# A change to a kernel

A Trainium2 kernel in raw Bass. Each change is traced through the code before it is run; then its result is given, and at the end why.

## The inputs

The reference program's inputs, by name, type and shape:

~~~text
L0_attn_z: float32 [4, 512, 128]
L0_attn_Wqkv: float32 [128, 384]
L0_attn_Wout: float32 [128, 128]
L0_ffn_centroids: float32 [8, 128]
L0_ffn_Wp: float32 [128, 128]
L0_ffn_bp: float32 [128]
L0_ffn_W1: float32 [8, 128, 512]
L0_ffn_b1: float32 [8, 512]
L0_ffn_W2: float32 [8, 512, 128]
L0_ffn_b2: float32 [8, 128]
L1_attn_Wq: float32 [128, 128]
L1_attn_bq: float32 [128]
L1_attn_Wk: float32 [128, 8]
L1_attn_bk: float32 [8]
L1_attn_Wv: float32 [128, 8]
L1_attn_bv: float32 [8]
L1_attn_Wo: float32 [128, 128]
L1_attn_bo: float32 [128]
L1_ffn_w_gate: float32 [352, 128]
L1_ffn_w_up: float32 [352, 128]
L1_ffn_w_down: float32 [128, 352]
~~~

## The kernel

This version passes the check below. Parts that the changes do not touch are left out, as marked.

~~~python
from contextlib import ExitStack
import concourse.bass as bass
import numpy as np
from concourse import mybir
F32 = mybir.dt.float32
BF16 = mybir.dt.bfloat16
F32R = mybir.dt.float32r
I32 = mybir.dt.int32
ALU = mybir.AluOpType
ACT = mybir.ActivationFunctionType
AX = mybir.AxisListType
P = 128
B, T, D = 4, 512, 128
NB = T // P
NT = B * NB
H, DK = 16, 8
HG = 4
G = H // HG
VW = 32
E, F, FC = 8, 512, 4
I = 352
BLK = 16
TERMS = 6
SR = TERMS * DK
MR = SR
KR = 96
SCALE = float(DK) ** -0.5
NEG = -1e30
EPS_LN = 1e-5
MAX_NORM, EPS_BALL, CLIP = 0.95, 1e-7, 0.99
S_BANK = (0, 1)
ST_BANK = (2, 4)
O_BANK = 6
M_BANK = 7
S_UNITS = [(0, (0, 1, 2, 3)), (1, (0, 1)), (1, (2, 3))] + [(2, (j,)) for j in range(HG)] + [
    (3, (j,)) for j in range(HG)]
NS = len(S_UNITS)
KB_AT = {0: (0, 512), 1: (512, 384), 3: (896, 128), 2: (1024, 256)}
PW = 1280
NV = HG + 1
def attention_order(layer):
    first = [("LN", 0, 0, 0), ("NORM", 0, 0, 0), ("XT", 0, 0, 0), ("Q", 0, 0, 0)]
    first += [("QS", 0, 0, 0), ("QH", 0, 0, 0)] * layer + [("K", 0, 0, 0), ("QM", 0, 0, 0)]
    first += [("KS", 0, 0, 0), ("KH", 0, 0, 0)] * layer + [("KM", 0, 0, 0), ("SPLITQ", 0, 0, 0), ("SPLITK", 0, 0, 0)]
    first += [("V", 0, 0, 0), ("LN", 1, 0, 0), ("NORM", 1, 0, 0)] + [("LOADA", 0, g, 0) for g in range(2)]
    steps = []
    for s in range(B + 2):
        o = []
        for g in range(G):
            turned = [("QS", s + 1, 0), ("QH", s + 1, 0)] * layer, [("KS", s + 1, 0), ("KH", s + 1, 0)] * layer
            misc = {
                0: [[("MP", s - 1, 3)], [("MT", s - 1, 3), ("PV", s - 2, 3), ("VA", s - 1, 0)], [("XT", s + 1, 0)],
                    [("OT", s - 2, 3)], [("Q", s + 1, 0)], turned[0]],
                1: [[("MP", s, 0)], [("MT", s, 0), ("PV", s - 1, 0)], [("K", s + 1, 0), ("QM", s + 1, 0)], [("ONT", s - 2, 0)],
                    turned[1], [("OT", s - 1, 0), ("KM", s + 1, 0)]],
                2: [[("MP", s, 1)], [("MT", s, 1), ("PV", s - 1, 1), ("SPLITQ", s + 1, 0), ("SPLITK", s + 1, 0)], [("WO", s - 2, 0)], [("LN", s + 2, 0)],
                    [("OT", s - 1, 1)], []],
                3: [[("MP", s, 2)], [("MT", s, 2), ("PV", s - 1, 2)], [("V", s + 1, 0)], [("NORM", s + 2, 0)],
                    [("OT", s - 1, 2)], []],
            }[g]
            for v in range(NV + 1):
                if s < B:
                    o.append(("S", s, g, 2 * v))
                if v < NV and 1 <= s <= B:
                    o.append(("ST", s - 1, g, v))
                if v < NV and s < B:
                    o.append(("S", s, g, 2 * v + 1))
                o += [(n, b, k, 0) for n, b, k in misc[v] if 0 <= b < B]
            ahead = [("LOADA", s + (g + 2) // G, (g + 2) % G), ("LOADB", s - 1 + (g + 2) // G, (g + 2) % G)]
            if s == 0:
                ahead = ahead[:1] + [("LOADB", 0, g - 2)] * (g >= 2)
            o += [(n, b, k, 0) for n, b, k in ahead if b < B]
        steps.append(o)
    return first, steps
ROUTING = [("LN", "NORM"), ("XT",), ("XH", "SQ"), ("DOT", "R0"), ("R1",), ("R2", "R3"), ("R4",), ("CT", "BB")]
def experts_order(b):
    o = []
    for e in range(E):
        if b * E + e + 1 < B * E:
            o.append(("WS", b + (e + 1) // E, (e + 1) % E, 0))
        for f in range(FC):
            o.append(("H", b, e, f))
            if b or e:
                o.append(("Y", b - (e == 0), (e - 1) % E, f))
        if b + 1 < B:
            o += [(n, b + 1, 0, 0) for n in ROUTING[e] if n != "BB"]
        if e == 0 and b:
            o.append(("BB", b, 0, 0))
    if b == B - 1:
        o += [("Y", B - 1, E - 1, t) for t in range(NB)]
    return o
LONE = 6
def fp4_order():
    pairs = NB // 2
    def hidden(m):
        b, t = m // pairs, 2 * (m % pairs)
        if 2 * m < LONE:
            return [("GU", b, t, 0), ("HH", b, t, 0), ("GU", b, t + 1, 0), ("HH", b, t + 1, 0)], []
        return [("GU", b, t, 0), ("GU", b, t + 1, 0)], [("HH", b, t, 0), ("HH", b, t + 1, 0)]
    def rest(m):
        b, k = m // pairs, m % pairs
        return [("HT", b, 2 * k, 0), ("HT", b, 2 * k + 1, 0), ("DN", b, k, 0)]
    o = [("XT", 0, 0, 0), ("LN", 1, 0, 0)] + hidden(0)[0]
    for m in range(B * pairs):
        b, k = m // pairs, m % pairs
        if k == pairs - 1 and b + 1 < B:
            o.append(("XT", b + 1, 0, 0))
            if b and b + 2 < B:
                o.append(("LN", b + 2, 0, 0))
        made, read = hidden(m + 1) if m + 1 < B * pairs else ([], [])
        if k == 0 and b < 2:
            o += [(n, b + 1, 0, 0) for n in ("NORM", "QX")]
        o += made + [("QH", b, k, 0)]
        o += read
        if m > 1:
            o.append(("DA", (m - 2) // pairs, (m - 2) % pairs, 0))
        if m:
            o += rest(m - 1)
        if k == pairs - 1 and b + 2 < B:
            o += [(n, b + 2, 0, 0) for n in (("NORM", "QX") if b else ("LN",))]
    m = B * pairs - 1
    return o + rest(m) + [("DA", n // pairs, n % pairs, 0) for n in (m - 1, m)]
def merged(one, two):
    at = [((i + 0.5) / len(one), 0, i) for i in range(len(one))] + [((i + 0.5) / len(two), 1, i) for i in range(len(two))]
    return [(one, two)[w][i] for _, w, i in sorted(at)]
def network_order():
    def of(stage, steps):
        return [(stage, *step) for step in steps]
    def upto(steps, mark):
        at = steps.index(mark)
        return steps[:at], steps[at:]
    def setup(*names):
        return [("SETUP", n, 0, 0, 0) for n in names]
    (first0, steps0), (first1, steps1) = attention_order(0), attention_order(1)
    o = of("A0", first0[:1]) + setup("QKCOLS") + of("A0", first0[1:2]) + setup("CLEAR")
    before, after = upto(of("A0", first0[2:]), ("A0", "LN", 1, 0, 0))
    o += before + setup("ROWS", "COLS", "CENT", "B1", "CENTP", "CENTT", "CNORM") + after + setup("ONES", "LOAD")
    o += of("A0", steps0[0]) + merged(of("A0", steps0[1]), [("SETUP", "LOADE", e, 0, 0) for e in range(E)])
# ... lines 139 to 151 left out
    more, last = upto(experts[3], ("M", "H", 3, 3, 0))
    o += plain + merged(norm, of("A1", first1[:2])) + merged(beside + more, of("A1", first1[2:]))
    o += merged(last, of("A1", steps1[0]))
    for s in range(1, B - 1):
        o += of("A1", steps1[s])
    o += merged(of("A1", steps1[B - 1]), of("F", [(n, 0, 0, 0) for n in ("LN", "NORM", "QX")]))
    beside, rest = upto(of("F", fp4_order()), ("F", "GU", LONE // NB, LONE % NB, 0))
    return o + merged(of("A1", steps1[B] + steps1[B + 1]), beside) + rest
def network(nc, z, wqkv, wout, cent, wp, bp, w1, b1, w2, b2, wq, bq, wk, bk, wv, bv, wo, bo,
            wg, wu, wd, rope_q, rope_k, pick, out):
    ctx = ExitStack()
    with ctx:
        def sb(name, shape, dt=F32):
            return ctx.enter_context(nc.sbuf_tensor(name, shape, dt))
        def sem(name):
            return ctx.enter_context(nc.semaphore(name))
        ps = ctx.enter_context(nc.psum_tensor("ps", [P, 8, 512], F32))
        misc = ps[:, M_BANK, :]
        x = sb("x", [P, NT, D])
        xn = sb("xn", [P, NB, D])
# ... lines 172 to 201 left out
        part = sb("part", [P, 2, 3, T], BF16)
        stA = sb("stA", [KR, 2, 2 * HG, T], BF16)
        stB = sb("stB", [KR, 2, 2 * HG, T], BF16)
        fill = sb("fill", [3, T], BF16)
        mx = sb("mx", [P, 2, NB, HG])
        mrest = sb("mrest", [P, NB, HG])
        mpart = sb("mpart", [P, 2, NB, 3, HG], BF16)
        mrow = sb("mrow", [3 * HG, T], BF16)
        pT = sb("pT", [P, 2, HG, PW])
        vraw = sb("vraw", [P, 2, NB, D])
        vA = sb("vA", [P, NB, H, VW])
        oT = sb("oT", [P, T])
        rec = sb("rec", [P, NB, HG])
        on = sb("on", [P, NB, D])
        onT = sb("onT", [P, T])
# ... lines 217 to 239 left out
        comb = sb("comb", [P, 2, NB, E])
        hT = pT[:].rearrange("p s j c -> p (s j c)")[:, 0:8 * T].rearrange("p (s c) -> p s c", s=8)
        xhT, sq, xmT = q32[:, 0, :], q32[:, 1, :], q32[:, 3, :]
        w_in = sb("w_in", [P, 2, 3, D])
# ... lines 244 to 253 left out
        tmp_x = w2f[:, 8 * I:8 * I + 2 * T].rearrange("p (s c) -> p s c", s=2)
        tmp_w = pT[:, 1, 0:2, :]
        xqT = part[:].rearrange("p c k t -> p (c k t)").bitcast(F32)[:, 0:2 * T].rearrange("p (s t) -> p s t", s=2)
        hqT = vraw[:].rearrange("p s t c -> p s (t c)")[:, :, 0:3 * P].rearrange("p s (r c) -> p s r c", r=3)
        dst = nc.dram_tensor("stack_scratch", [B, 2, TERMS, D, T], BF16).ap()
        dmx = nc.dram_tensor("max_scratch", [B, G, 3, HG, T], BF16).ap()
# ... lines 260 to 263 left out
        M = {n: sem(n + "_m") for n in "xsplit wsplit xnT xh xhT sq dot roots1 roots2 r_a r_b comb ct combT bb bbd h ge y acc".split()}
        R = {n: sem(n + "_r") for n in "xs xq hb xnT gu si hh hq ht hqT dn done".split()}
# ... lines 266 to 270 left out
        ld_w1 = sem("ld_w1")
        made = sem("made")
        made_w = sem("made_w")
        dve_seq = sem("dve_seq")
# ... lines 275 to 277 left out
        def link(eng, ins):
            which, s = ("dve", dve_seq) if eng is nc.vector else ("pool", pool_seq)
            cnt[which] += 1
            ins.then_inc(s, 1)
            eng.wait_ge(s, cnt[which])
        N = {n: sem(n) for n in ("stat", "norm", "rstd", "xt")}
        both = ("xnT q k v qhi khi qrest krest qmid kmid split vraw va store "
                "sc maxd mt negm mpart mstore st ex pv oTs ot on ont onTs wo xdone").split()
        rotary = "qs ks qf kf qsum ksum kacc kparts rotq rotk bias".split()
        A = []
        for layer in range(2):
            a = {n: sem(f"{n}_{layer}") for n in both + rotary * layer}
            for n in ("loadA", "loadB", "mload"):
                a[n] = [sem(f"{n}{g}_{layer}") for g in range(G)]
            A.append(a)
        STORES = (6, 3)
        NLA = (2, 1)
        def attention_sync(sp, layer, name, b, g, u):
            a = A[layer]
            i = b * G + g
            hs = slice(g * HG, (g + 1) * HG)
            if name == "SPLITQ":
                sp.wait_ge(a["split"], b + 1 if layer else 2 * b + 1)
                sp.dma_start(dst[b, 0, 0:3].rearrange("g p t -> p g t"), part[:, 0, 0:3, :]).then_inc(a["store"], 16)
                sp.dma_start(dst[b, 0, 3:5].rearrange("g p t -> p g t"), part[:, 0, 0:2, :]).then_inc(a["store"], 16)
                sp.dma_start(dst[b, 0, 5], part[:, 0, 0, :]).then_inc(a["store"], 16)
            elif name == "SPLITK":
                if layer == 0:
                    sp.wait_ge(a["split"], 2 * b + 2)
# ... lines 307 to 309 left out
            elif name in ("LOADA", "LOADB"):
                st, ld, used, per = (stA, "loadA", "sc", NS) if name == "LOADA" else (stB, "loadB", "st", NV)
                ws = slice((g % 2) * HG, (g % 2 + 1) * HG)
                if name == "LOADA" and i == 0 and layer == 0:
                    sp.wait_ge(cleared_a, 2)
                if name == "LOADA" and g == 0:
                    sp.wait_ge(a["store"], 16 * STORES[layer] * (b + 1))
                if i >= 2:
# ... lines 318 to 323 left out
                if name == "LOADB":
                    sp.wait_ge(a["mstore"], 16 * (i + 1))
                    sp.dma_start(st[MR:MR + 3, 0, ws, :], dmx[b, g]).then_inc(a["mload"][g], 16)
            elif name == "MT":
                sp.wait_ge(a["negm"], i + 1)
                sp.dma_start(dmx[b, g].rearrange("c h t -> (c h) t"), mrow[:]).then_inc(a["mstore"], 16)
        def attention_tensor(pe, take, layer, name, b, g, u):
            a = A[layer]
            i = b * G + g
            if name == "S":
                qb, heads = S_UNITS[u]
                n = i * NS + u
                if u == 0:
                    pe.wait_ge(cleared_a, 2)
                    pe.wait_ge(a["loadA"][g], 16 * NLA[layer] * (b + 1))
                    if layer:
                        pe.wait_ge(a["kacc"], b + 1)
                if n >= 2:
                    pe.wait_ge(a["maxd"], n - 1)
                w = (qb + 1) * P
                bank = S_BANK[n % 2]
                for m, j in enumerate(heads):
                    h = (g % 2) * HG + j
                    kk = stA[:, 1, h, :] if layer == 0 else kA[:, b, :]
                    pe.matmul(ps[:, bank, m * w:(m + 1) * w], stA[:, 0, h, qb * P:w], kk[:, 0:w],
                              start=(m == 0), stop=False)
                diagonal = ps[:, bank, 0:len(heads) * w].rearrange("p (h k) -> p h k", k=w)[:, :, w - P:w]
                pe.matmul(diagonal, identb[:], mask_qk[:].unsqueeze(1).broadcast_to([P, len(heads), P]),
                          start=False, stop=True).then_inc(a["sc"], 1)
            elif name == "ST":
                n = i * NV + u
                if u == 0:
                    pe.wait_ge(a["loadB"][g], 16 * NLA[layer] * (b + 1))
                    pe.wait_ge(a["mload"][g], 16 * (b + 1))
                    pe.wait_ge(ld_fill, 16)
                if n >= 2:
                    pe.wait_ge(a["ex"], n - 1)
                base = ST_BANK[n % 2]
                todo = [(u, kb) for kb in (0, 1, 3)] if u < HG else [(j, 2) for j in range(HG)]
                for j, kb in todo:
                    h = (g % 2) * HG + j
                    at = (KB_AT[kb][0] if u < HG else j * 256)
                    w = T - kb * P
                    o = ps[:, base + at // 512, at % 512:at % 512 + w]
                    kk = stB[:, 1, h, :] if layer == 0 else kA[:, b, :]
                    pe.matmul(o, kk[:, kb * P:(kb + 1) * P], stB[:, 0, h, kb * P:T], start=(at % 512 == 0), stop=False)
                if u < HG:
                    pe.matmul(ps[:, base, 0:P], identb[:], mask_kq[:], start=False, stop=True)
                    last = pe.matmul(ps[:, base + 1, :].rearrange("p (a c) -> p a c", a=NB)[:, 0:4:3, :], identb[:],
                                     mask_kq[:].unsqueeze(1).broadcast_to([P, 2, P]), start=False, stop=True)
                else:
                    for c in range(2):
                        last = pe.matmul(ps[:, base + c, :].rearrange("p (h k) -> p h k", h=2)[:, :, 0:P], identb[:],
                                         mask_kq[:].unsqueeze(1).broadcast_to([P, 2, P]), start=False, stop=True)
                last.then_inc(a["st"], 1)
            elif name == "PV":
                pe.wait_ge(a["ex"], (i + 1) * NV)
                if i == 0 and layer == 0:
                    pe.wait_ge(made, MADE)
                pe.wait_ge(a["va"], b + 1)
                if i:
                    pe.wait_ge(a["oTs"], i)
                for kb in range(NB):
                    off, w = KB_AT[kb]
                    for j in range(HG):
                        last = pe.matmul(ps[VW * j:VW * (j + 1), O_BANK, kb * P:T],
                                         vA[:, kb, g * HG + j if layer == 0 else 0, :],
                                         pT[:, g % 2, j, off:off + w], start=(kb == 0), stop=(kb == NB - 1))
                last.then_inc(a["pv"], 1)
            elif name == "MT":
                pe.wait_ge(a["mpart"], i + 1)
                take(a["negm"], i + 1)
                for qb in range(NB):
                    last = pe.matmul(misc[0:3 * HG, qb * P:(qb + 1) * P],
                                     mpart[:, g % 2, qb].rearrange("p k j -> p (k j)"), identb[:], start=True, stop=True)
                last.then_inc(a["mt"], 1)
            elif name == "XT":
                pe.wait_ge(N["norm"], 2 * B * layer + b + 1)
                take(a["xnT"], b + 1)
                for t in range(NB):
                    last = pe.transpose(misc[:, t * P:(t + 1) * P], xn[:, t, :], ident[:])
                last.then_inc(N["xt"], 1)
            elif name in ("Q", "QS", "K", "KS"):
                if b == 0 and layer == 0:
                    pe.wait_ge(made_w, 3)
                pe.wait_ge(a["xnT"], b + 1)
                done = {"Q": ("qrest", "qf")[layer], "K": ("krest", "kf")[layer], "QS": "rotq", "KS": "rotk"}[name]
                take(a[done], b + 1)
                w = {("Q", 0): wqp[0], ("Q", 1): wqp[1], ("QS", 1): wqs, ("K", 0): wkp, ("K", 1): wkr,
                     ("KS", 1): wks}[name, layer]
                m = w.shape[1]
                pe.matmul(misc[0:m, :], w[:], xnT[:], start=True, stop=True).then_inc(a[name.lower()], 1)
            elif name == "V":
                take(a["vraw"], b + 1)
                w = wqkv_sb[:, 2 * D:3 * D] if layer == 0 else wkv1[:, 1, :]
                m = D if layer == 0 else DK
                for t in range(NB):
                    last = pe.matmul(misc[:, t * m:(t + 1) * m], xnT[:, t * P:(t + 1) * P], w, start=True, stop=True)
                last.then_inc(a["v"], 1)
            elif name == "OT":
                pe.wait_ge(a["oTs"], i + 1)
                take(a["on"], i + 1)
                for t in range(NB):
                    last = pe.transpose(misc[:, t * P:(t + 1) * P], oT[:, t * P:(t + 1) * P], ident[:])
                last.then_inc(a["ot"], 1)
            elif name == "ONT":
                pe.wait_ge(a["on"], (b + 1) * G)
                take(a["onTs"], b + 1)
                for t in range(NB):
                    last = pe.transpose(misc[:, t * P:(t + 1) * P], on[:, t, :], ident[:])
                last.then_inc(a["ont"], 1)
            elif name == "WO":
                pe.wait_ge(a["onTs"], b + 1)
                take(a["xdone"], b + 1)
# ... lines 438 to 441 left out
        def attention_scalar(act, layer, name, b, g, u):
            a = A[layer]
            i = b * G + g
            if name == "ST":
                n = i * NV + u
                if u == 0 and i >= 2:
                    act.wait_ge(a["pv"], i - 1)
                act.wait_ge(a["st"], n + 1)
                base = ST_BANK[n % 2]
                src = ps[:, base:base + 2, :]
                if u < HG:
                    dst_ = pT[:, g % 2, u, 0:1024]
                    src = src.rearrange("p a c -> p (a c)")
                else:
                    dst_ = pT[:, g % 2, :, 1024:PW]
                    src = src.rearrange("p a (h c) -> p (a h) c", h=2)
                act.activation(dst_, src, ACT.Exp, scale=SCALE).then_inc(a["ex"], 1)
            elif name == "MT":
                act.wait_ge(a["mt"], i + 1)
                if i:
                    act.wait_ge(a["mstore"], 16 * i)
                elif layer:
                    act.wait_ge(A[0]["mstore"], 16 * B * G)
                act.activation(mrow[:], misc[0:3 * HG, :], ACT.Copy).then_inc(a["negm"], 1)
            elif name == "XT":
                act.wait_ge(N["xt"], 2 * B * layer + b + 1)
                if b:
                    act.wait_ge(a["v"], b)
                act.activation(xnT[:], misc[:], ACT.Copy).then_inc(a["xnT"], 1)
            elif name in ("Q", "K") and layer == 0:
                act.wait_ge(a[name.lower()], b + 1)
                if b:
                    act.wait_ge(a["store"], 16 * STORES[0] * b)
                act.activation(part[:, "QK".index(name), 0, :], misc[:], ACT.Copy).then_inc(a[name.lower() + "hi"], 1)
            elif name in ("QH", "KH"):
                c, m = "QK".index(name[0]), (P, SR)[name == "KH"]
                act.wait_ge(a[name[0].lower() + "sum"], b + 1)
                if b and c == 0:
                    act.wait_ge(a["store"], 16 * STORES[1] * b)
                elif b:
                    act.wait_ge(a["kacc"], b)
                elif layer:
                    act.wait_ge(A[0]["store"], 16 * STORES[0] * B)
                act.activation(part[0:m, c, 0, :], q32[0:m, 2 * c, :], ACT.Copy).then_inc(a[name[0].lower() + "hi"], 1)
            elif name in ("QM", "KM"):
                c, m = "QK".index(name[0]), (P, SR)[layer and name == "KM"]
                act.wait_ge(a[name[0].lower() + "rest"], b + 1)
                act.activation(part[0:m, c, 1, :], rest_of(layer, c)[0:m], ACT.Copy).then_inc(a[name[0].lower() + "mid"], 1)
            elif name == "V" and layer == 0:
                act.wait_ge(a["v"], b + 1)
                if b >= 2:
                    act.wait_ge(a["va"], b - 1)
                act.activation(vraw[:, b % 2].rearrange("p n d -> p (n d)"), misc[:], ACT.Copy).then_inc(a["vraw"], 1)
            elif name == "PV":
                act.wait_ge(a["pv"], i + 1)
                if i:
                    act.wait_ge(a["ot"], i)
                act.activation(oT[:], ps[:, O_BANK, :], ACT.Copy).then_inc(a["oTs"], 1)
            elif name == "ONT":
                act.wait_ge(a["ont"], b + 1)
                if b:
                    act.wait_ge(a["wo"], b)
                act.activation(onT[:], misc[:], ACT.Copy).then_inc(a["onTs"], 1)
        def rest_of(layer, c):
            return q32[:, (c, 2 * c + 1)[layer], :]
        def attention_vector(dve, layer, name, b, g, u):
            a = A[layer]
            i = b * G + g
            xs = x[:, b * NB:(b + 1) * NB, :]
            if name in ("Q", "K") and layer == 0:
                c = "QK".index(name)
                if b:
                    dve.wait_ge(a["split"], 2 * b)
                dve.wait_ge(a[name.lower() + "hi"], b + 1)
                nc.vector.tensor_tensor(rest_of(0, c), misc, part[:, c, 0, :], ALU.subtract).then_inc(a[name.lower() + "rest"], 1)
            elif name == "QS":
                dve.wait_ge(a["qs"], b + 1)
                nc.vector.scalar_tensor_tensor(rot[:, 1, :], misc, cols[:, 2:3], rq[:, 1, :], ALU.add,
                                               ALU.mult).then_inc(a["rotq"], 1)
            elif name == "KS":
                dve.wait_ge(a["ks"], b + 1)
                nc.vector.scalar_tensor_tensor(rotk[:, 1, :], misc[0:SR, :], cols[0:SR, 4:5], rk[:, 1, :], ALU.add,
                                               ALU.mult).then_inc(a["rotk"], 1)
            elif name == "Q" and layer:
                dve.wait_ge(a["q"], b + 1)
                if b:
                    dve.wait_ge(a["split"], b)
                else:
                    dve.wait_ge(M["dot"], B)
                nc.vector.scalar_tensor_tensor(rot[:, 0, :], misc, cols[:, 1:2], rq[:, 0, :], ALU.add,
                                               ALU.mult).then_inc(a["qf"], 1)
            elif name == "K" and layer:
                dve.wait_ge(a["k"], b + 1)
                if b:
                    dve.wait_ge(a["kacc"], b)
                nc.vector.scalar_tensor_tensor(rotk[:, 0, :], misc[0:SR, :], cols[0:SR, 3:4], rk[:, 0, :], ALU.add,
                                               ALU.mult).then_inc(a["kf"], 1)
            elif name == "V" and layer:
                dve.wait_ge(a["v"], b + 1)
                if b >= 2:
                    dve.wait_ge(a["va"], b - 1)
                nc.vector.tensor_tensor(vraw[:, b % 2, :, 0:DK], misc[:, 0:NB * DK].rearrange("p (t c) -> p t c", t=NB),
                                        bvb[:].unsqueeze(1).broadcast_to([P, NB, DK]), ALU.add).then_inc(a["vraw"], 1)
# ... lines 545 to 550 left out
            elif name == "S":
                qb, heads = S_UNITS[u]
                n = i * NS + u
                if u == 0 and i >= 2:
                    dve.wait_ge(a["mpart"], i - 1)
                dve.wait_ge(a["sc"], n + 1)
                w = (qb + 1) * P
                nh = len(heads)
                nc.vector.tensor_reduce(
                    mx[:, g % 2, qb, heads[0]:heads[0] + nh],
                    ps[:, S_BANK[n % 2], 0:nh * w].rearrange("p (h k) -> p h k", h=nh), AX.X, ALU.max,
                ).then_inc(a["maxd"], 1)
            elif name == "MP":
                dve.wait_ge(a["maxd"], (i + 1) * NS)
                if i >= 2:
# ... lines 566 to 571 left out
                nc.vector.tensor_tensor(lo, mrest[:], mid, ALU.subtract).then_inc(a["mpart"], 1)
            elif name in ("LN", "NORM"):
                norm_vector(dve, 2 * B * layer + b, name, b, (ld_x[b], 16) if layer == 0 else (M["acc"], (b + 1) * E))
            elif name == "OT":
                dve.wait_ge(a["ot"], i + 1)
                if b and g == 0:
                    dve.wait_ge(a["ont"], b)
                o4 = misc.rearrange("p (t j c) -> p t j c", t=NB, j=HG)
                link(nc.vector, nc.vector.reciprocal(rec[:], o4[:, :, :, DK]))
                nc.vector.tensor_tensor(
                    on[:, :, g * HG * DK:(g + 1) * HG * DK].rearrange("p t (j c) -> p t j c", j=HG),
                    o4[:, :, :, 0:DK], rec[:].unsqueeze(3).broadcast_to([P, NB, HG, DK]), ALU.mult,
                ).then_inc(a["on"], 1)
            elif name == "WO":
                dve.wait_ge(a["wo"], b + 1)
                if layer:
# ... lines 588 to 590 left out
        def attention_gpsimd(pool, layer, name, b, g, u):
            a = A[layer]
            i = b * G + g
            if name == "LN":
                norm_gpsimd(pool, 2 * B * layer + b)
            elif name in ("QM", "KM") and layer == 0:
                c = "QK".index(name[0])
                pool.wait_ge(a[name[0].lower() + "mid"], b + 1)
# ... lines 599 to 605 left out
            elif name in ("QH", "KH"):
                c, m = "QK".index(name[0]), (P, SR)[name == "KH"]
                pool.wait_ge(a[name[0].lower() + "hi"], b + 1)
                nc.gpsimd.tensor_tensor(rest_of(1, c)[0:m], q32[0:m, 2 * c, :], part[0:m, c, 0, :],
                                        ALU.subtract).then_inc(a[name[0].lower() + "rest"], 1)
            elif name in ("QM", "KM"):
                c, m = "QK".index(name[0]), (P, SR)[name == "KM"]
                pool.wait_ge(a[name[0].lower() + "mid"], b + 1)
                nc.gpsimd.tensor_tensor(part[0:m, c, 2, :], rest_of(1, c)[0:m], part[0:m, c, 1, :],
                                        ALU.subtract).then_inc(a["kparts" if c else "split"], 1)
            elif name == "VA":
                pool.wait_ge(a["vraw"], b + 1)
                if b:
                    pool.wait_ge(a["pv"], b * G)
                if layer:
                    pool.wait_ge(N["norm"], 2 * B * layer + b + 1)
                    xs = x[:, b * NB:(b + 1) * NB, :]
                    nc.gpsimd.tensor_tensor(xs, xs, bob[:].unsqueeze(1).broadcast_to([P, NB, D]), ALU.add).then_inc(a["bias"], 1)
                if layer == 0:
                    nc.gpsimd.tensor_copy(vA[:, :, :, 0:DK], vraw[:, b % 2].rearrange("p n (h c) -> p n h c", h=H)).then_inc(a["va"], 1)
                else:
                    nc.gpsimd.tensor_copy(vA[:, :, 0, 0:DK], vraw[:, b % 2, :, 0:DK]).then_inc(a["va"], 1)
        def setup_sync(sp, name, c):
            if name == "LOAD":
                sp.wait_ge(cleared_b, 1)
                sp.dma_start(stB[MR:MR + 3, 1], fill[:].unsqueeze(1).broadcast_to([3, 2 * HG, T])).then_inc(ld_fill, 16)
            elif name == "LOADE":
                sp.dma_start(w1_sb[:, c, :], w1[c]).then_inc(ld_we, 16)
                sp.dma_start(w2_sb[:, c], w2[c].rearrange("(c p) n -> p c n", p=P)).then_inc(ld_we, 16)
        def setup_tensor(pe, take, name, c):
# ... lines 636 to 654 left out
            elif name == "TW":
                pe.wait_ge(setup["su_wq"], c + 1)
                take(setup["su_took"], 5 + c)
                for r in range(3):
                    m = min(P, I - r * P)
                    if c < 2:
                        last = pe.transpose(misc[:, r * P:r * P + m], w_in[0:m, c, r, :], ident[0:m, 0:m])
                    else:
                        last = pe.transpose(misc[0:m, r * P:(r + 1) * P], w_dn[:, r * P:r * P + m], ident[:])
                last.then_inc(bank, 1)
        def block_scales(v, n, sc, inv):
            link(nc.vector, nc.vector.tensor_reduce(sc, v.rearrange("p (k c) -> p k c", c=BLK), AX.X, ALU.max,
                                                    apply_absolute_value=True))
            link(nc.vector, nc.vector.tensor_scalar(sc, sc, 1.0 / 6.0, 1e-12, ALU.mult, ALU.max))
            link(nc.vector, nc.vector.reciprocal(inv, sc))
            return nc.vector.tensor_scalar(inv, inv, 1.0 - 2.0 ** -24, None, ALU.mult)
        def binades(v, n, inv, tmp):
            y, m = (tmp[:, k, 0:n] for k in range(2))
            link(nc.vector, nc.vector.tensor_tensor(y.rearrange("p (k c) -> p k c", c=BLK), v.rearrange("p (k c) -> p k c", c=BLK),
                                                    inv.unsqueeze(2).broadcast_to([P, n // BLK, BLK]), ALU.mult))
            link(nc.vector, nc.vector.tensor_scalar(m.bitcast(I32), y.bitcast(I32), 0x7F800000, None, ALU.bitwise_and))
            return nc.vector.tensor_scalar(m, m, 1.0, 1.5 * 2.0 ** 22, ALU.max, ALU.mult)
        def on_grid(eng, n, tmp):
            y, m = (tmp[:, k, 0:n] for k in range(2))
            link(eng, eng.tensor_tensor(y, y, m, ALU.add))
            return eng.tensor_tensor(y, y, m, ALU.subtract)
        def scaled(eng, n, out_, sc, tmp):
            return eng.tensor_tensor(out_.rearrange("p (k c) -> p k c", c=BLK),
                                     tmp[:, 0, 0:n].rearrange("p (k c) -> p k c", c=BLK),
                                     sc.unsqueeze(2).broadcast_to([P, n // BLK, BLK]), ALU.mult)
        def setup_vector(dve, name, c):
# ... lines 686 to 719 left out
            elif name == "QW":
# ... lines 721 to 723 left out
                if c == 0:
                    dve.wait_ge(ld_f, 16 * 5)
                    dve.wait_ge(A[0]["pv"], B * G)
                link(v, block_scales(w, m, sc, inv))
                link(v, binades(w, m, inv, tmp_w))
# ... lines 729 to 735 left out
            elif name == "TW":
                dve.wait_ge(bank, 5 + c)
                if c < 2:
                    v.tensor_copy(wguT[:, c, :], misc[:, 0:I]).then_inc(took, 1)
                else:
                    v.tensor_copy(wdT[:, 0:2, :].rearrange("p r n -> p (r n)"), misc[:, 0:2 * P])
                    v.tensor_copy(wdT[0:I - 2 * P, 2, :], misc[0:I - 2 * P, 2 * P:3 * P]).then_inc(took, 1)
# ... lines 743 to 763 left out
        def setup_gpsimd(pool, name):
            if name == "CLEAR":
                nc.gpsimd.memset(stB[:].rearrange("p c h t -> p (c h t)"), 0.0).then_inc(cleared_b, 1)
            elif name == "ONES":
                nc.gpsimd.memset(vA[:].rearrange("p n h c -> p (n h c)"), 0.0).then_inc(made, 1)
                pool.wait_ge(made, 8)
                nc.gpsimd.memset(vA[:, :, :, DK], 1.0).then_inc(made, 1)
                nc.gpsimd.memset(kA[:], 1.0).then_inc(made, 1)
                nc.gpsimd.iota(order8[:], pattern=[[-1, E]], base=E, channel_multiplier=0,
                               allow_small_or_imprecise_dtypes=True).then_inc(made, 1)
                pool.wait_ge(made, MADE)
            if name != "CENT":
                return
            pool.wait_ge(setup["su_scale"], 1)
            nc.gpsimd.tensor_tensor(cs[:, 2:3], cs[:, 1:2], half[0:E, 0:1], ALU.pow).then_inc(setup["su_root"], 1)
        def norm_vector(dve, n, name, b, ready):
            xs = x[:, b * NB:(b + 1) * NB, :]
            if name == "LN":
                dve.wait_ge(*ready)
                if n:
# ... lines 784 to 789 left out
                ins.then_inc(N["stat"], 1)
            else:
                dve.wait_ge(N["rstd"], n + 1)
                if n:
# ... lines 794 to 798 left out
        def norm_gpsimd(pool, n):
            pool.wait_ge(N["stat"], n + 1)
            link(nc.gpsimd, nc.gpsimd.tensor_scalar(veps[:], mv[:, :, 1], EPS_LN, None, ALU.add))
            nc.gpsimd.tensor_tensor(rstd[:], veps[:], half[:, 0:NB], ALU.pow).then_inc(N["rstd"], 1)
        def experts_tensor(pe, take, name, b, e, f):
            if name == "XT":
                pe.wait_ge(N["norm"], B + b + 1)
                take(M["xnT"], b + 1)
# ... lines 807 to 833 left out
            elif name == "H":
                n = (b * E + e) * FC + f
                if n == 0:
                    pe.wait_ge(ld_we, 16 * 2 * E)
                    pe.wait_ge(A[0]["ex"], B * G * NV)
                if n >= 2:
                    pe.wait_ge(M["ge"], n - 1)
                if f == 0:
                    pe.wait_ge(M["xsplit"], b + 1)
                    pe.wait_ge(M["wsplit"], b * E + e + 1)
                bank, slot, fs = ps[:, ST_BANK[0] + n % 2, :], (b * E + e) % 2, slice(f * P, (f + 1) * P)
                pe.matmul(bank, w_hi[:, slot, fs], x_hi[:, b % 2, :], start=True, stop=False)
                pe.matmul(bank, w_hi[:, slot, fs], x_lo[:, b % 2, :], start=False, stop=False)
                pe.matmul(bank, w_lo[:, slot, fs], x_hi[:, b % 2, :], start=False, stop=True).then_inc(M["h"], 1)
            elif name == "Y":
# ... lines 849 to 853 left out
                for c in range(FC):
                    last = pe.matmul(ps[:, ST_BANK[1] + m % 2, f * P:(f + 1) * P], hT[:, (m % 2) * FC + c, f * P:(f + 1) * P],
                                     w2_sb[:, e, c, :], start=(c == 0), stop=(c == FC - 1))
                if f == NB - 1:
                    last.then_inc(M["y"], 1)
        def experts_scalar(act, name, b, e, f):
            if name == "XT":
                act.wait_ge(N["xt"], B + b + 1)
                if b == 0:
                    act.wait_ge(A[0]["split"], 2 * B)
                else:
                    act.wait_ge(M["xsplit"], b)
                    act.wait_ge(M["xh"], b)
                act.activation(xmT, misc, ACT.Copy).then_inc(M["xnT"], 1)
            elif name == "XH":
                act.wait_ge(M["xh"], b + 1)
                if b:
                    act.wait_ge(M["dot"], b)
                else:
                    act.wait_ge(setup["su_took"], 2)
                    act.wait_ge(A[0]["split"], 2 * B)
# ... lines 875 to 880 left out
            elif name == "H":
                n = (b * E + e) * FC + f
                m = b * E + e
                act.wait_ge(M["h"], n + 1)
                if f == 0 and m >= 2:
                    act.wait_ge(M["y"], m - 1)
                if n == 0:
                    act.wait_ge(A[0]["pv"], B * G - 1)
                act.activation(hT[:, (m % 2) * FC + f, :], ps[:, ST_BANK[0] + n % 2, :], ACT.Gelu,
                               bias=b1c[:, e * FC + f:e * FC + f + 1]).then_inc(M["ge"], 1)
        def experts_vector(dve, name, b, e, f):
            v = nc.vector
            cb = comb[:, b % 2]
            if name in ("LN", "NORM"):
                norm_vector(dve, B + b, name, b, (A[0]["xdone"], b + 1))
            elif name == "XT":
                dve.wait_ge(M["xnT"], b + 1)
                if b >= 2:
# ... lines 899 to 914 left out
            elif name == "BB":
                dve.wait_ge(M["bb"], b + 1)
                xs = x[:, b * NB:(b + 1) * NB, :]
                v.tensor_tensor(xs, misc.rearrange("p (t c) -> p t c", t=NB), xs, ALU.add).then_inc(M["bbd"], 1)
            elif name == "Y" and f == NB - 1:
                m = b * E + e
                dve.wait_ge(M["y"], m + 1)
# ... lines 922 to 924 left out
                for t in range(NB):
                    xt = x[:, b * NB + t, :]
                    ins = v.scalar_tensor_tensor(xt, ps[:, ST_BANK[1] + m % 2, t * P:(t + 1) * P], cb[:, t, e:e + 1], xt,
                                                 ALU.mult, ALU.add)
                ins.then_inc(M["acc"], 1)
# ... lines 930 to 932 left out
            def each(ap):
                return ap.unsqueeze(2).broadcast_to(eight)
            def same(ap):
                return ap.unsqueeze(1).broadcast_to(eight)
# ... lines 937 to 982 left out
        def experts_gpsimd(pool, name, b, e, f):
            g_ = nc.gpsimd
            if name == "LN":
                norm_gpsimd(pool, B + b)
            elif name == "SQ":
# ... lines 988 to 995 left out
        def gu_bank(n):
            return 0 if n <= LONE else 2 * (n % 2)
        def turn_bank(n):
            return ps[:, O_BANK, :] if n % 2 and n > LONE - 4 else misc
        def down_at(m):
            if m < LONE // 2 - 2:
                return ps[:, 0:2, I:I + P]
            return ps[:, ST_BANK[1] + m % 2, 0:2 * P].rearrange("p (k c) -> p k c", k=2)
        def fp4_tensor(pe, take, name, b, t, u):
            n = b * NB + t
            if name == "XT":
                pe.wait_ge(R["xq"], b + 1)
                take(R["xnT"], b + 1)
# ... lines 1009 to 1011 left out
            elif name == "GU":
# ... lines 1013 to 1018 left out
                elif n == LONE:
                    pe.wait_ge(R["hh"], n)
                    pe.wait_ge(A[1]["ex"], B * G * NV)
                else:
                    pe.wait_ge(R["hh"], n - 1)
                if n == LONE + 2:
                    pe.wait_ge(R["done"], LONE // 2 - 2)
                for c in range(2):
                    last = pe.matmul(ps[:, gu_bank(n) + c, 0:I], xqT[:, b % 2, t * P:(t + 1) * P], wguT[:, c, :],
                                     start=True, stop=True)
                last.then_inc(R["gu"], 1)
            elif name == "HT":
# ... lines 1031 to 1033 left out
                elif n >= LONE - 1:
                    pe.wait_ge(R["hqT"], n - 1)
                else:
                    pe.wait_ge(A[1]["oTs"], B * G)
                for r in range(3):
                    m = min(P, I - r * P)
# ... lines 1040 to 1054 left out
        def fp4_scalar(act, name, b, t, u):
            n = b * NB + t
            if name == "XT":
                act.wait_ge(N["xt"], 3 * B + b + 1)
                if b >= 2:
# ... lines 1060 to 1064 left out
            elif name == "GU":
# ... lines 1066 to 1068 left out
                if n < LONE:
                    act.activation(gs[:, n % 2, :], ps[:, gu_bank(n), 0:I], ACT.Tanh, scale=0.5).then_inc(R["si"], 1)
                else:
                    act.activation(gs[:, n % 2, :], ps[:, gu_bank(n), 0:I], ACT.Silu).then_inc(R["si"], 1)
            elif name == "HT":
                act.wait_ge(R["ht"], n + 1)
                if n >= 2:
                    act.wait_ge(R["dn"], n // 2)
                elif n == 0:
                    act.wait_ge(A[1]["va"], B)
                bank = turn_bank(n)
                act.activation(hqT[:, n % 2, 0:2, :].rearrange("p r c -> p (r c)"), bank[:, 0:2 * P], ACT.Copy)
                act.activation(hqT[0:I - 2 * P, n % 2, 2, :], bank[0:I - 2 * P, 2 * P:3 * P], ACT.Copy).then_inc(R["hqT"], 1)
        def fp4_vector(dve, name, b, t, u):
            v = nc.vector
            n = b * NB + t
            if name in ("LN", "NORM"):
                norm_vector(dve, 3 * B + b, name, b, (A[1]["xdone"], b + 1))
            elif name == "QX":
# ... lines 1088 to 1094 left out
            elif name == "HH":
                dve.wait_ge(R["si"], n + 1)
                if n >= 4:
                    dve.wait_ge(R["hb"], n // 2 - 1)
                h, g, up = hh[:, (n // 2) % 2, n % 2, :], gs[:, n % 2, :], ps[:, gu_bank(n) + 1, 0:I]
                if n < LONE:
                    link(v, v.scalar_tensor_tensor(h, g, 1.0, ps[:, gu_bank(n), 0:I], ALU.add, ALU.mult))
# ... lines 1102 to 1137 left out
        def _(sp):
# ... lines 1139 to 1159 left out
            sp.dma_start(cent_sb[:], cent).then_inc(ld_e, 16)
            sp.wait_ge(made, 7)
            for c, w in ((0, wg), (1, wu)):
                sp.dma_start(w_in[:, c, 0:2, :], w[0:2 * P, :].rearrange("(r p) k -> p r k", p=P)).then_inc(ld_f, 16)
# ... lines 1164 to 1178 left out
        def _(pe):
            pe.wait_ge(made, 3)
            free = [None]
            def take(s, value):
                if free[0]:
                    pe.wait_ge(*free[0])
                free[0] = (s, value)
# ... lines 1186 to 1195 left out
        def _(act):
            for stage, *step in order:
                if stage in ("A0", "A1"):
                    attention_scalar(act, int(stage[1]), *step)
                elif stage == "M":
                    experts_scalar(act, *step)
                elif stage == "F":
                    fp4_scalar(act, *step)
        @block.vector
        def _(dve):
            nc.vector.memset(stA[:, 0].rearrange("p h t -> p (h t)"), 0.0).then_inc(cleared_a, 1)
            nc.vector.memset(ones[:], 1.0).then_inc(made_w, 1)
            for stage, *step in order:
                if stage in ("A0", "A1"):
                    attention_vector(dve, int(stage[1]), *step)
                elif stage == "SETUP":
                    setup_vector(dve, *step[:2])
                elif stage == "M":
                    experts_vector(dve, *step)
                elif stage == "F":
                    fp4_vector(dve, *step)
        @block.gpsimd
        def _(pool):
            link(nc.gpsimd, nc.gpsimd.memset(ident[:], 0.0))
            link(nc.gpsimd, nc.gpsimd.affine_select(ident[:], ident[:], compare_op=ALU.not_equal, fill=1.0, base=0,
                                                    pattern=[[-1, P]], channel_multiplier=1))
            nc.gpsimd.tensor_copy(identb[:], ident[:]).then_inc(made, 1)
            for m, step, mul in ((mask_qk, -1, 1), (mask_kq, 1, -1)):
                link(nc.gpsimd, nc.gpsimd.memset(m[:], 0.0))
                nc.gpsimd.affine_select(m[:], m[:], compare_op=ALU.is_ge, fill=NEG, base=0,
                                        pattern=[[step, P]], channel_multiplier=mul).then_inc(made, 1)
            nc.gpsimd.memset(half[:], -0.5).then_inc(made, 1)
            nc.gpsimd.memset(phalf[:], 0.5).then_inc(made, 1)
            nc.gpsimd.memset(w_in[:, :, 2, :], 0.0).then_inc(made, 1)
            nc.gpsimd.memset(fill[:], 1.0).then_inc(made, 1)
            pool.wait_ge(made, 7)
            for stage, *step in order:
                if stage in ("A0", "A1"):
# ... lines 1234 to 1240 left out
MADE = 11
_INS = ["L0_attn_z", "L0_attn_Wqkv", "L0_attn_Wout", "L0_ffn_centroids", "L0_ffn_Wp", "L0_ffn_bp", "L0_ffn_W1",
        "L0_ffn_b1", "L0_ffn_W2", "L0_ffn_b2", "L1_attn_Wq", "L1_attn_bq", "L1_attn_Wk", "L1_attn_bk", "L1_attn_Wv",
        "L1_attn_bv", "L1_attn_Wo", "L1_attn_bo", "L1_ffn_w_gate", "L1_ffn_w_up", "L1_ffn_w_down"]
def shape_constants():
    pos = np.arange(T, dtype=np.float32)
    freqs = (np.float32(1.0) / np.float32(10000.0) ** (np.arange(0, DK, 2, dtype=np.float32) / np.float32(DK)))
    ang = pos[None, :] * freqs.astype(np.float32)[:, None]
    s, c = np.sin(ang), np.cos(ang)
    cc, ss = np.concatenate([c, -c]), np.concatenate([s, s])
    rope_q = np.stack([np.repeat(cc, H, 0), np.repeat(ss, H, 0)]).astype(np.float32)
    rope_k = np.stack([np.tile(cc, (TERMS, 1)), np.tile(ss, (TERMS, 1))]).astype(np.float32)
    pick = np.zeros((SR, 3), np.float32)
    for term, p in enumerate((0, 0, 0, 1, 1, 2)):
        pick[term * DK:(term + 1) * DK, p] = 1.0
    return {"rope_q": rope_q, "rope_k": rope_k, "pick": pick}
def kernel(**inputs):
# ... lines 1258 to 1263 left out
    for name, a in given:
        arrays[f"in_{name}_dram"] = a
        args.append(nc.dram_tensor(f"in_{name}_dram", a.shape, _mybir.dt.from_np(a.dtype), kind="ExternalInput").ap())
    args.append(nc.dram_tensor("out_0_dram", (B, T, D), F32, kind="ExternalOutput").ap())
# ... lines 1268 to 1271 left out
~~~

## The check

Each version is built for the chip and then run in the instruction-level simulator with its race detector on. The run must end, and the outputs must be finite and agree with the reference within bounds. A version can fail by a data race, a semaphore race, a deadlock, NaN or inf, wrong values, a read of memory that it has not written, or a refusal by the build. The simulator fills memory that was never written with NaN and refuses most reads of bytes that still belong to an earlier tile. The race detector takes semaphore waits and drains, with what follows from them, as order. Queue order serves between TensorE's matmuls and transposes, except in the row-tile case below; on another engine it does not order a compute instruction's write after an earlier compute instruction's read, whatever the distance. It also counts as data races, when nothing orders them, two engines on one PSUM bank and 32-partition quadrant, reads included; two matmuls from different row tiles of one tiling mode into one bank and quadrant; and two Pool instructions in which different Q7 cores both read or both write the same 16 partitions, the cores being counted from each operand's start partition. A wait on an engine's compute instruction covers its earlier compute instructions. Most reads of SBUF or PSUM bytes last written under another tensor's name are refused, padding included.

## Change 1, to the kernel above

~~~diff
--- before.py
+++ after.py
@@ -48,15 +48,15 @@
         o = []
         for g in range(G):
             turned = [("QS", s + 1, 0), ("QH", s + 1, 0)] * layer, [("KS", s + 1, 0), ("KH", s + 1, 0)] * layer
+            p = (s - 1, g - 1) if g else (s - 2, G - 1)
             misc = {
-                0: [[("MP", s - 1, 3)], [("MT", s - 1, 3), ("PV", s - 2, 3), ("VA", s - 1, 0)], [("XT", s + 1, 0)],
-                    [("OT", s - 2, 3)], [("Q", s + 1, 0)], turned[0]],
-                1: [[("MP", s, 0)], [("MT", s, 0), ("PV", s - 1, 0)], [("K", s + 1, 0), ("QM", s + 1, 0)], [("ONT", s - 2, 0)],
-                    turned[1], [("OT", s - 1, 0), ("KM", s + 1, 0)]],
-                2: [[("MP", s, 1)], [("MT", s, 1), ("PV", s - 1, 1), ("SPLITQ", s + 1, 0), ("SPLITK", s + 1, 0)], [("WO", s - 2, 0)], [("LN", s + 2, 0)],
-                    [("OT", s - 1, 1)], []],
-                3: [[("MP", s, 2)], [("MT", s, 2), ("PV", s - 1, 2)], [("V", s + 1, 0)], [("NORM", s + 2, 0)],
-                    [("OT", s - 1, 2)], []],
+                0: [[("MP", s - 1, 3)], [("MT", s - 1, 3), ("VA", s - 1, 0), ("OT", s - 2, 2)], [("XT", s + 1, 0)],
+                    [], [("Q", s + 1, 0)], turned[0]],
+                1: [[("MP", s, 0)], [("MT", s, 0), ("OT", s - 2, 3)], [("K", s + 1, 0), ("QM", s + 1, 0)], [("ONT", s - 2, 0)],
+                    turned[1], [("KM", s + 1, 0)]],
+                2: [[("MP", s, 1)], [("MT", s, 1), ("OT", s - 1, 0), ("SPLITQ", s + 1, 0), ("SPLITK", s + 1, 0)],
+                    [("WO", s - 2, 0)], [("LN", s + 2, 0)], [], []],
+                3: [[("MP", s, 2)], [("MT", s, 2), ("OT", s - 1, 1)], [("V", s + 1, 0)], [("NORM", s + 2, 0)], [], []],
             }[g]
             for v in range(NV + 1):
                 if s < B:
@@ -65,6 +65,8 @@
                     o.append(("ST", s - 1, g, v))
                 if v < NV and s < B:
                     o.append(("S", s, g, 2 * v + 1))
+                if 1 <= v <= NB and 0 <= p[0] < B:
+                    o.append(("PV", p[0], p[1], v - 1))
                 o += [(n, b, k, 0) for n, b, k in misc[v] if 0 <= b < B]
             ahead = [("LOADA", s + (g + 2) // G, (g + 2) % G), ("LOADB", s - 1 + (g + 2) // G, (g + 2) % G)]
             if s == 0:
@@ -377,19 +379,20 @@
                                          mask_kq[:].unsqueeze(1).broadcast_to([P, 2, P]), start=False, stop=True)
                 last.then_inc(a["st"], 1)
             elif name == "PV":
-                pe.wait_ge(a["ex"], (i + 1) * NV)
-                if i == 0 and layer == 0:
-                    pe.wait_ge(made, MADE)
-                pe.wait_ge(a["va"], b + 1)
-                if i:
-                    pe.wait_ge(a["oTs"], i)
-                for kb in range(NB):
-                    off, w = KB_AT[kb]
-                    for j in range(HG):
-                        last = pe.matmul(ps[VW * j:VW * (j + 1), O_BANK, kb * P:T],
-                                         vA[:, kb, g * HG + j if layer == 0 else 0, :],
-                                         pT[:, g % 2, j, off:off + w], start=(kb == 0), stop=(kb == NB - 1))
-                last.then_inc(a["pv"], 1)
+                if u == 0:
+                    pe.wait_ge(a["ex"], (i + 1) * NV)
+                    if i == 0 and layer == 0:
+                        pe.wait_ge(made, MADE)
+                    pe.wait_ge(a["va"], b + 1)
+                    if i:
+                        pe.wait_ge(a["oTs"], i)
+                off, w = KB_AT[u]
+                for j in range(HG):
+                    last = pe.matmul(ps[VW * j:VW * (j + 1), O_BANK, u * P:T],
+                                     vA[:, u, g * HG + j if layer == 0 else 0, :],
+                                     pT[:, g % 2, j, off:off + w], start=(u == 0), stop=(u == NB - 1))
+                if u == NB - 1:
+                    last.then_inc(a["pv"], 1)
             elif name == "MT":
                 pe.wait_ge(a["mpart"], i + 1)
                 take(a["negm"], i + 1)
@@ -492,7 +495,7 @@
                 if b >= 2:
                     act.wait_ge(a["va"], b - 1)
                 act.activation(vraw[:, b % 2].rearrange("p n d -> p (n d)"), misc[:], ACT.Copy).then_inc(a["vraw"], 1)
-            elif name == "PV":
+            elif name == "PV" and u == NB - 1:
                 act.wait_ge(a["pv"], i + 1)
                 if i:
                     act.wait_ge(a["ot"], i)
~~~

### Trace

1. Hunks in order.
 - Hunk 1, `attention_order`: adds `p = (s-1, g-1)` or `(s-2, 3)`, takes PV out of `misc`, and moves each OT to v=1 of the following group.
 - Hunk 2: emits `("PV", p[0], p[1], v-1)` for v=1..4, placed before the misc entries of that v.
 - Hunk 3, TensorE PV: the waits (`ex`, `made`, `va`, `oTs`) run at u=0, one key block runs per u, and `pv` is incremented at u=3. It touches O_BANK 6, `vA` and `pT`.
 - Hunk 4, ScalarE PV: the evacuation to `oT` runs only at u=3.

2. Is each PV and OT still emitted exactly once? At g=1,2,3, p is (s-1,0), (s-1,1), (s-1,2), and at g=0 it is (s-2,3). With s in 0..5 and `0 <= p[0] < B`, that gives 16 groups of four, the last at s=5, g=0. The v loop runs to NV=5, so v=1..4 exist. OT entries are (s-2,2) at g=0, (s-2,3) at g=1, (s-1,0) at g=2 and (s-1,1) at g=3. Batch 3 has these at s=4 g=2, s=4 g=3, s=5 g=0 and s=5 g=1. The count is 16, and `pv`, `oTs`, `ot` and `on` each still reach 16.

3. Does accumulation survive the split? u=0 writes columns 0:512 of bank 6 with `start=True`, and u=1,2,3 write 128:512, 256:512 and 384:512 with `start=False`. Each j has its own 32-partition quadrant. The Trainium skill's PSUM page says a first matmul clears the bank on the quadrants it writes, and later ones add where the bit is set. The interleaved matmuls go to banks 0-5 (S, ST) or 7 (misc), so nothing clears the bits of bank 6. The operand `vA[:, u, ...]` has M=32 and K=128, as in the old loop with kb=u. `KB_AT[2]` is (1024,256), also as before.

4. Can ScalarE still be reading bank 6 when the next group starts? PV(i,0) waits `oTs >= i`. The i-th `oTs` is the evacuation of group i-1, which itself waited `pv >= i`, posted on the last matmul of u=3. Pieces 1..3 of group i follow in PE order, and ScalarE does not touch the bank until `pv >= i+1`. No bank conflict arises.

5. `oT` is a single buffer, and OT now comes a group later. The evacuation of group i waits `ot >= i`, which is posted by OT(i-1). For i=1 (s=1, g=2) the order is PV(0,1,0) at v=1, MT, OT(0,0), then the other pieces at v=2..4, with ScalarE's copy at v=4. OT(0,0) therefore precedes it. For i=4, the PV is at s=2, g=1 and OT(0,3) is at v=1 of that group. For i=15 (s=5, g=0), OT(3,2) follows PV piece 0. The wait is always met by an earlier entry, and it covers the write after the PE read.

6. Does OT(i-1) find its data? It waits `oTs >= i`, posted at v=4 of the preceding group, which is earlier in the order. PV(i,0) makes the same wait just before it.

7. Misc bank 7: at v=1 the order is MT then OT. `take(a["on"], i+1)` waits for MT's `negm` before the transposes. The next user waits for `on`. VectorE executes OT at the same place in the order. `rec` is rewritten after `ot >= i+1`. PE posts that only after a later `take` has waited on the previous `on` (MT stands between successive OTs), so the earlier read of `rec` is ordered.

8. `on` and `onT`: ONT(s-2) at g=1, v=3 waits `on >= (b+1)*G`. OT(s-2,3) is now at g=1, v=1, just before it. OT(s-1,0) at g=2, v=1 waits `ont >= b`, met by that ONT. WO(s-2) follows at g=2, v=2. For b=3, OT is at s=5 g=1 v=1, ONT at v=3 and WO at g=2. That order closes the question.

9. `pT` has two slots. ScalarE's ST with u=0 waits `pv >= i-1`, so PV(i-2) must be whole. ST of group i starts at v=0, and PV(i-2) ended at v=4 of the preceding group, so its last piece comes first. PV(i-1), running during group i, reads the other slot. Its `ex >= i*NV` was reached in the preceding group.

10. VA is the exposed place. `("VA", s-1, 0)` stays at g=0, v=1, and waits `pv >= b*G`. For s=2 that is `pv >= 4`, which PV(0,3) posts at piece 3, now at v=4. The wait therefore points forward in the list, where it formerly pointed back. Data is safe, because all four pieces have read `vA` before the Pool rewrites it. Does PE need the Pool between v=1 and v=4? XT(s+1) needs `norm`, from g=3 of an earlier step. ST needs `ex` from ScalarE. S needs `maxd` from VectorE. Q takes `xnT`. VectorE's layer-0 Q waits `split >= 2b`, posted by the Pool one step earlier. The layer-1 QS/QH pair is at v=5, and its Pool part comes after piece 3. `va >= b+1` is first needed by PV(s-1,0) at g=1. There is no cycle in a plain step.

11. Merged steps. steps1[3] takes F LN, NORM, QX at fractions 1/6, 1/2, 5/6. LN may sit behind VA, but NORM at 1/2 is well past g=0's v=4 (about 0.2). For steps1[4]+steps1[5], about 55 entries, VA is index 5 (0.10) and piece 3 is index 12 (0.23). The F list before GU(6) has 25 entries: LN 1 at index 1 (0.06) is ahead of VA, and NORM 1 at index 6 (0.26) is after piece 3. Between them lie GU/HH 0 and 1, and HH needs ScalarE and VectorE in the printed lines. Line 1013-1018 and the tail of HH are left out.

12. Layer 0 beside the experts: lines 139-151, which merge steps0[4] and steps0[5] with routing and experts, are left out. ScalarE's H waits `A[0]["pv"] >= 15`, reached at piece 3 of (3,2), directly after the last ST. PE's own H waits for all 80 `ex`. A block would need H number 2 (`M["ge"] >= 1`) to fall between that ST and the adjacent PV piece. QW's `pv >= 16` moves three pieces later within a short step. A routing entry that makes PE need the Pool inside the VA window cannot be excluded, but nothing printed shows one.

13. No printed wait or access fails. Numbers are unchanged, since the same matmuls accumulate in the same order. The riskiest point is VA's forward wait on `pv`. It closes because no printed PE entry between v=1 and v=4 waits on Pool work queued behind VA, and `va` is first needed at g=1. The residual risk is a deadlock in the unprinted layer-0 merge. The forecast is a pass.

Verdict before the run: it passes the check (chance of passing: 82 in 100).

### Result

The version passed the check. It also gave the right result on a Trainium2 chip.

## Why change 1 passed

A near version deadlocked:

~~~text
DeadlockException: Deadlock detected!
simulate(): machine quiescent with 24 timeline(s) still parked — deadlock:
  core 0 I-1195: parked on SemWait { wait: SyncWait { sync_type: semaphore, id: 166, ant_name: Some("qrest_0"), wait_mode: sem_ge_imm, wait_value: Some(4), wait_reg: None }, receive_overhead_ns: 29 }
  core 0 I-199: parked on SemWait { wait: SyncWait { sync_type: semaphore, id: 174, ant_name: Some("sc_0"), wait_mode: sem_ge_imm, wait_value: Some(99), wait_reg: None }, receive_overhead_ns: 0 }
[cut]
~~~

From that version to this one:

~~~diff
--- before.py
+++ after.py
@@ -51,12 +51,11 @@
             p = (s - 1, g - 1) if g else (s - 2, G - 1)
             misc = {
-                0: [[("MP", s - 1, 3), ("VA", s - 1, 0)], [("MT", s - 1, 3)], [("XT", s + 1, 0)],
-                    [], [("Q", s + 1, 0), ("OT", s - 2, 2)], turned[0]],
-                1: [[("MP", s, 0)], [("MT", s, 0)], [("K", s + 1, 0), ("QM", s + 1, 0)], [],
-                    turned[1] + [("OT", s - 2, 3)], [("KM", s + 1, 0)]],
-                2: [[("MP", s, 1)], [("MT", s, 1), ("SPLITQ", s + 1, 0), ("SPLITK", s + 1, 0)], [("ONT", s - 2, 0)], [("LN", s + 2, 0)],
-                    [("WO", s - 2, 0), ("OT", s - 1, 0)], []],
-                3: [[("MP", s, 2)], [("MT", s, 2)], [("V", s + 1, 0)], [("NORM", s + 2, 0)],
-                    [("OT", s - 1, 1)], []],
+                0: [[("MP", s - 1, 3)], [("MT", s - 1, 3), ("VA", s - 1, 0), ("OT", s - 2, 2)], [("XT", s + 1, 0)],
+                    [], [("Q", s + 1, 0)], turned[0]],
+                1: [[("MP", s, 0)], [("MT", s, 0), ("OT", s - 2, 3)], [("K", s + 1, 0), ("QM", s + 1, 0)], [("ONT", s - 2, 0)],
+                    turned[1], [("KM", s + 1, 0)]],
+                2: [[("MP", s, 1)], [("MT", s, 1), ("OT", s - 1, 0), ("SPLITQ", s + 1, 0), ("SPLITK", s + 1, 0)],
+                    [("WO", s - 2, 0)], [("LN", s + 2, 0)], [], []],
+                3: [[("MP", s, 2)], [("MT", s, 2), ("OT", s - 1, 1)], [("V", s + 1, 0)], [("NORM", s + 2, 0)], [], []],
             }[g]
             for v in range(NV + 1):
~~~

The tightest wait is on ScalarE. Before copying bank 6 into the single `oT`, its PV branch runs `act.wait_ge(a["ot"], i)`, which OT of group i-1 must post. In this version every OT stands at v=1, ahead of piece 3 of the next PV at v=4, where ScalarE makes that wait. Where MT stands just before it, OT's `take` waits for MT's `negm`, which ScalarE produces before its PV copy. In the unmerged order of s=4 and s=5 the later OTs have no MT before them, and `take` waits for the reader of an OT, ONT or WO that stands earlier in the list.

The near version put `("OT", s - 2, 2)` at g=0, v=4, after both PV piece 3 and `("Q", s + 1, 0)`. At s=2 TensorE issues Q of batch 3, and OT(0,2)'s `take` then waits `qrest_0 >= 4`, the value in the message. VectorE produces `qrest` only after `qhi`. ScalarE's Q copy, which posts `qhi`, stands behind PV(0,3), which waits `ot >= 3`, and only OT(0,2) posts that. The cycle follows from the printed code.

The parked `sc_0` wait at 99 equals 9 × NS, likely the load of group 10 queued behind the stall; its wait is in left-out lines. The deciding rule comes from the code: each queue takes its waits in list order, and `take` makes each user of bank 7 wait for the previous one's reader. That rule fits the parked wait in the message.

The trace in hindsight. The forecast was right. Step 5 decided it: it placed OT(i-1) before the ScalarE copy that waits `ot >= i` and checked groups 1, 4 and 15. Step 7 added that OT's `take` waits for `negm`, which holds only where MT stands just before OT. One statement is false: step 7 says that MT stands between successive OTs. The filter `0 <= b < B` drops MT after (3,3), so in the unmerged list OT(3,1), OT(3,2) and OT(3,3) follow one another with no other user of bank 7 between them. Its conclusion on `rec` holds, because each OT's own `take` waits for the previous `on` there. Step 13 ranked VA's forward wait as riskiest, while the near version's message fits the `oT` hand-over. Steps 11 and 12 rested partly on left-out lines. The pass settles their doubts about the merged orders and VA for the simulator's run.

To carry over. When a PSUM evacuation and the transpose that frees its single SBUF buffer are rescheduled, check that the transpose precedes the evacuation's wait, and that no `take` before it waits on a copy queued behind that evacuation on the same engine.
